# A change to a kernel

A Trainium2 kernel in raw Bass. Each change is traced through the code before it is run; then its result is given, and at the end why.

## The inputs

The reference program's inputs, by name, type and shape:

~~~text
x: float32 [1, 256, 64, 64]
L0_conv_w_qkv: float32 [768, 256]
L0_conv_w_proj: float32 [256, 256]
L0_conv_temperature: float32 [8, 1, 1]
L0_ffn_Wr: float32 [256, 8]
L0_ffn_br: float32 [8]
L0_ffn_W1: float32 [8, 256, 512]
L0_ffn_b1: float32 [8, 512]
L0_ffn_W2: float32 [8, 512, 256]
L0_ffn_b2: float32 [8, 256]
L0_ffn_gamma: float32 [256]
L0_ffn_beta: float32 [256]
L1_conv_W1: float32 [128, 256]
L1_conv_b1: float32 [128]
L1_conv_W2: float32 [128, 128]
L1_conv_b2: float32 [128]
L1_conv_Wout: float32 [256, 128]
L1_conv_bout: float32 [256]
L1_ffn_W_gat: float32 [256, 16]
L1_ffn_att_src: float32 [4, 4]
L1_ffn_att_dst: float32 [4, 4]
L1_ffn_b_gat: float32 [16]
L1_ffn_ln_gamma: float32 [16]
L1_ffn_ln_beta: float32 [16]
L1_ffn_W1: float32 [4, 256, 512]
L1_ffn_b1: float32 [4, 512]
L1_ffn_W2: float32 [4, 512, 256]
L1_ffn_b2: float32 [4, 256]
L1_ffn_edge_index: int32 [2, 1048576]
~~~

## The kernel

This version passes the check below. Parts that the changes do not touch are left out, as marked.

~~~python
import concourse.bass as bass
from concourse import mybir
from contextlib import ExitStack
F32 = mybir.dt.float32
F16 = mybir.dt.float16
I32 = mybir.dt.int32
ALU = mybir.AluOpType
ACT = mybir.ActivationFunctionType
AX = mybir.AxisListType
P = 128
C = 256
KC = C // P
N = 4096
CH = 512
NCH = N // CH
NT = N // P
HEADS = 8
DH = C // HEADS
QS, KS = 16.0, 1024.0
# ... lines 20 to 23 left out
    def sb(self, name, shape, dt=F32):
        return self.stack.enter_context(self.nc.sbuf_tensor(f"{self.stage}_{name}", shape, dt))
    def ps(self, name, shape, dt=F32):
        return self.stack.enter_context(self.nc.psum_tensor(f"{self.stage}_{name}", shape, dt))
    def sem(self, name, start=1):
        sem = self.nc.alloc_semaphore(name=f"{self.stage}_{name}")
        if start:
            self.nc.sync.sem_inc(sem, start)
        self.spent.append(sem)
        return sem
# ... lines 34 to 314 left out
def attention_stage(nc, passed, temp, qk_dram, v_dram, attn, stack_ident, den_pick):
# ... lines 316 to 320 left out
    with ExitStack() as s:
# ... lines 322 to 329 left out
        half = m.sb("half_sums", [P, 2, 2, CH])
# ... lines 331 to 334 left out
        rden = m.sb("rden", [P, 4, 1])
        ones32 = m.sb("ones32", [P, DH])
        s_ps = m.ps("s_ps", [P, 2, 2, CH])
        o_ps = m.ps("o_ps", [P, 2, CH])
        den_ps = m.ps("den_ps", [P, CH])
        t_ps = m.ps("t_ps", [P, 4, DH + 1])
        stacks_loaded = [m.sem("stacks_loaded0"), m.sem("stacks_loaded1")]
        temp_loaded, bias_ready, tneg_ready = m.sem("temp_loaded"), m.sem("bias_ready"), m.sem("tneg_ready")
        s_ready, exp_done, pv_done = m.sem("s_ready"), m.sem("exp_done"), m.sem("pv_done", start=4)
        half_done, quad_done, oct_done, den_done = m.sem("half_done", start=4), m.sem("quad_done", start=2), m.sem("oct_done"), m.sem("den_done")
        o_copied, t_ready, attn_done, rden_done = m.sem("o_copied"), m.sem("t_ready"), m.sem("attn_done"), m.sem("rden_done")
# ... lines 346 to 359 left out
        def _(pe):
            def scores(G, u, b, column):
# ... lines 362 to 373 left out
            def close(G):
                pe.wait_ge(oct_done, (G + 1) * OCTS + 1)
                for j in range(OCTS):
                    mm = nc.tensor.matmul(den_ps[32 * j:32 * j + 32], ones32[:], octs[:, j], start=True, stop=True,
                                          skip_group_check=True)
                mm.then_inc(den_done, 1)
            def turn(G, blk):
# ... lines 381 to 384 left out
                nc.tensor.matmul(t_ps[:, blk, 0:DH], oc[:, cols], stack_ident[:], start=True, stop=True,
                                 skip_group_check=True)
# ... lines 387 to 405 left out
            def after_first(hp, b, last):
# ... lines 407 to 409 left out
                G = (2 * hp + b + 1) * NCH
# ... lines 411 to 431 left out
        def _(act):
            act.wait_ge(bias_ready, 3)
            act.sem_inc(exp_done, 1)
            with act.Fori(0, HEADS) as h:
                for qc in range(NCH):
                    G = h * NCH + qc
                    for u in range(PAIRS):
# ... lines 439 to 444 left out
                        nc.scalar.activation(probs[:, w % 4, 2 * (u % 2):2 * (u % 2) + 2], s_ps[:, u % 2], ACT.Exp,
                                             bias=nbias[:, bass.ds(h, 1)], scale=1.0 / (QS * KS)).then_inc(exp_done, 1)
        @block.gpsimd
        def _(pool):
            with pool.Fori(0, HEADS) as h:
                for qc, w in [(qc, w) for qc in range(NCH) for w in range(QUADS)]:
                    G = h * NCH + qc
# ... lines 452 to 507 left out
def projection_stage(nc, x, wprojT, attn, res):
    with ExitStack() as s:
        m = Memory(nc, s, "projection")
        w = m.sb("wproj_sb", [P, KC, C])
        o_ps = m.ps("proj_ps", [P, 2, KC, CH])
        w_loaded, x_loaded = m.sem("w_loaded"), m.sem("x_loaded")
        projected, added = m.sem("projected"), m.sem("added")
# ... lines 515 to 520 left out
        def _(pe):
            pe.wait_ge(w_loaded, 17)
            with pe.Fori(0, NCH // 2) as i:
                for b in range(2):
                    n = 2 * i + b
                    pe.wait_ge(added, 2 * i + 1)
# ... lines 527 to 533 left out
        def _(dve):
            dve.wait_ge(x_loaded, 17)
            with dve.Fori(0, NCH // 2) as i:
                for b in range(2):
# ... lines 538 to 540 left out
                    dve.tensor_tensor(chunk, chunk, o_ps[:, b], ALU.add).then_inc(added, 1)
def layer_norm_stage(nc, name, src, dst, eps_value, ones_mean, col_sum=None):
    with ExitStack() as s:
# ... lines 544 to 556 left out
        def pipeline(eng, step):
            with eng.Fori(0, NCH // 2 - 1) as i:
                for b in range(2):
                    step(2 * i + b, b, True)
            for b in range(2):
                step(NCH - 2 + b, b, b == 0)
        @block.tensor
        def _(pe):
# ... lines 565 to 570 left out
            def step(n, b, following):
                if following:
                    mean(n + 1, 1 - b)
                pe.wait_ge(squared, n + 2)
                pe.wait_ge(sd_ready, n + 1)
                for k in range(KC):
                    mm = nc.tensor.matmul(var_ps[:, b], ones_mean[:], sq[:, b, k], start=k == 0, stop=k == KC - 1)
                mm.then_inc(var_ready, 1)
            mean(0, 0)
            pipeline(pe, step)
# ... lines 581 to 589 left out
        def _(act):
            act.wait_ge(eps_ready, 2)
            with act.Fori(0, NCH // 2) as i:
                for b in range(2):
# ... lines 594 to 596 left out
                    nc.scalar.activation(sd[:, b], var_ps[:, b], ACT.Sqrt, bias=eps[:]).then_inc(sd_ready, 1)
        @block.vector
        def _(dve):
            def centre(n, b):
                dve.wait_ge(mean_ready, n + 2)
                dve.wait_ge(normed, n + 1)
                dve.tensor_tensor(xc[:, b], src[:, :, bass.ds(n * CH, CH)],
                                  mean_ps[:, b:b + 1].to_broadcast([P, KC, CH]), ALU.subtract).then_inc(centred, 1)
            def step(n, b, following):
                if following:
                    centre(n + 1, 1 - b)
                dve.wait_ge(sd_ready, n + 3)
                dve.reciprocal(rstd[:, b], sd[:, b]).then_inc(rstd_ready, 1)
                dve.wait_ge(centred, n + 3)
                dve.wait_ge(rstd_ready, n + 3)
                cols = bass.ds(n * CH, CH)
                if col_sum is None:
                    dve.tensor_tensor(dst[:, :, cols], xc[:, b], rstd[:, b:b + 1].to_broadcast([P, KC, CH]), ALU.mult)\
                        .then_inc(normed, 1)
                    return
                for k in range(KC):
                    ins = dve.scalar_tensor_tensor(
                        dst[:, k, cols], xc[:, b, k], 1.0, rstd[:, b], ALU.mult, ALU.mult,
                        accum_out=sums[:, k:k + 1, bass.ds(n, 1)].rearrange("p k o -> p (k o)"))
                ins.then_inc(normed, 1)
            dve.memset(eps[:], eps_value).then_inc(eps_ready, 1)
            centre(0, 0)
            pipeline(dve, step)
            if col_sum is not None:
                dve.wait_ge(normed, NCH + 2)
                dve.reduce_sum(col_sum[:], sums[:], axis=AX.X).then_inc(normed, 1)
def routing_stage(nc, a, col_sum, top_w, top_i):
    E = 8
    CAPACITY = float(-(-N * 5 // (4 * E)))
    with ExitStack() as s:
# ... lines 632 to 640 left out
        loaded, mean_ready, logits_ready = m.sem("loaded"), m.sem("mean_ready"), m.sem("logits_ready")
        step, exp_in, exp_out, w_ready, ws_ready = (m.sem(x) for x in ("step", "exp_in", "exp_out", "w_ready", "ws_ready"))
# ... lines 643 to 657 left out
        def _(act):
            for n, (src, dst, bias, total) in enumerate(((0, 1, 1, 2), (4, 5, 5, 6), (7, 8, 9, 10))):
                act.wait_ge(exp_in, n + 2)
                w = E if n < 2 else 2
                nc.scalar.activation(row[:, dst, 0:w], row[:, src, 0:w], ACT.Exp, bias=one[:, bias:bias + 1],
                                     accum_out=one[:, total:total + 1]).then_inc(exp_out, 1)
        @block.vector
        def _(dve):
            count = [0]
            def chain(ins):
                count[0] += 1
                ins.then_inc(step, 1)
# ... lines 670 to 674 left out
            chain(dve.tensor_tensor(row[:, 0], lg_ps[:], br[:], ALU.add))
            def softmax(n, src, dst, neg, total, w):
                chain(dve.reduce_max(one[:, neg - 1:neg], row[:, src, 0:w], axis=AX.X))
                dve.tensor_scalar(one[:, neg:neg + 1], one[:, neg - 1:neg], -1.0, None, ALU.mult).then_inc(exp_in, 1)
                dve.wait_ge(exp_out, n + 2)
                chain(dve.reciprocal(one[:, total + 1:total + 2], one[:, total:total + 1]))
                return dve.tensor_scalar(row[:, dst, 0:w], row[:, dst, 0:w], one[:, total + 1:total + 2], None, ALU.mult)
            chain(softmax(0, 0, 1, 1, 2, E))
            chain(dve.tensor_scalar(row[:, 2], row[:, 1], float(N), None, ALU.mult))
            chain(dve.reciprocal(row[:, 3], row[:, 2]))
# ... lines 685 to 693 left out
def expert_stage(nc, a, xn, top_w, top_i, z):
    F = 512
    KF = F // P
    with ExitStack() as s:
        m = Memory(nc, s, "expert")
        w1 = m.sb("w1_sb", [P, 2, KC, F])
        w2 = m.sb("w2_sb", [P, 2, KF, C])
        b1 = m.sb("b1_sb", [P, 2, KF])
        b2 = m.sb("b2_sb", [P, 2, KC])
# ... lines 703 to 705 left out
        h_ps = m.ps("hidden_ps", [P, 2, CH])
        y_ps = m.ps("y_ps", [P, 2, KC, CH])
        loaded, weighted = m.sem("loaded"), m.sem("weighted")
        h_ready, h_done, y_ready, z_done = m.sem("h_ready"), m.sem("h_done"), m.sem("y_ready"), m.sem("z_done")
        block = s.enter_context(nc.Block())
        @block.sync
        def _(sp):
            for j in range(2):
                e = sp.value_load(top_i[0:1, j:j + 1], min_val=0, max_val=7)
                sp.dma_start(w1[:, j], a["w1"].rearrange("e (k p) f -> p e k f", p=P)[:, bass.ds(e, 1)]
                             .rearrange("p o k f -> p (o k) f")).then_inc(loaded, 16)
                sp.dma_start(w2[:, j], a["w2"].rearrange("e (k p) d -> p e k d", p=P)[:, bass.ds(e, 1)]
                             .rearrange("p o k d -> p (o k) d")).then_inc(loaded, 16)
                sp.dma_start(b1[:, j], a["b1"].rearrange("p (e k) -> p e k", k=KF)[:, bass.ds(e, 1)]
                             .rearrange("p o k -> p (o k)")).then_inc(loaded, 16)
                sp.dma_start(b2[:, j], a["b2"].rearrange("p (e k) -> p e k", k=KC)[:, bass.ds(e, 1)]
                             .rearrange("p o k -> p (o k)")).then_inc(loaded, 16)
        @block.tensor
        def _(pe):
            pe.wait_ge(weighted, 6)
            with pe.Fori(0, NCH // 2) as i:
                for b in range(2):
                    n = 2 * i + b
                    def out(q):
                        pe.wait_ge(h_done, 8 * n + q + 2)
                        for o in range(KC):
                            mm = nc.tensor.matmul(y_ps[:, b, o], w2[:, q // KF, q % KF, o * P:(o + 1) * P], hid[:, q % 4],
                                                  start=q == 0, stop=q == 2 * KF - 1)
                        mm.then_inc(y_ready, 1)
                    for q in range(2 * KF):
                        pe.wait_ge(h_done, 8 * n + max(q - 1, 0) + 1)
                        for k in range(KC):
                            mm = nc.tensor.matmul(h_ps[:, q % 2], w1[:, q // KF, k, (q % KF) * P:(q % KF + 1) * P],
                                                  xn[:, k, bass.ds(n * CH, CH)], start=k == 0, stop=k == KC - 1)
                        mm.then_inc(h_ready, 1)
# ... lines 741 to 747 left out
        def _(act):
            act.wait_ge(loaded, 16 * 8 + 1)
            with act.Fori(0, NCH) as n:
                for q in range(2 * KF):
                    act.wait_ge(h_ready, 8 * n + q + 2)
                    act.wait_ge(y_ready, 8 * n + max(q - 3, 0) + 1)
                    nc.scalar.activation(hid[:, q % 4], h_ps[:, q % 2], ACT.Gelu,
                                         bias=b1[:, q // KF, q % KF:q % KF + 1]).then_inc(h_done, 1)
        @block.vector
        def _(dve):
            dve.wait_ge(loaded, 16 * 8 + 1)
            for j in range(2):
                dve.tensor_scalar(w2[:, j], w2[:, j], top_w[:, j:j + 1], None, ALU.mult).then_inc(weighted, 1)
                dve.tensor_scalar(b2w[:, j], b2[:, j], top_w[:, j:j + 1], None, ALU.mult).then_inc(weighted, 1)
            dve.wait_ge(weighted, 5)
            dve.tensor_tensor(b2s[:], b2w[:, 0], b2w[:, 1], ALU.add).then_inc(weighted, 1)
            dve.wait_ge(weighted, 6)
            with dve.Fori(0, NCH // 2) as i:
                for b in range(2):
                    n = 2 * i + b
                    dve.wait_ge(y_ready, 8 * n + 8 + 1)
                    for o in range(KC):
                        ins = dve.scalar_tensor_tensor(z[:, o, bass.ds(n * CH, CH)], y_ps[:, b, o], b2s[:, o:o + 1],
                                                       xn[:, o, bass.ds(n * CH, CH)], ALU.add, ALU.add)
                    ins.then_inc(z_done, 1)
def affine_residual_stage(nc, a, zn, res):
    with ExitStack() as s:
        m = Memory(nc, s, "affine_residual")
        gb = m.sb("gamma_beta", [P, 2, KC])
        loaded, scaled, added = m.sem("loaded"), m.sem("scaled"), m.sem("added")
        block = s.enter_context(nc.Block())
        @block.sync
        def _(sp):
            sp.dma_start(gb[:, 0], a["gamma"].rearrange("p k -> p k")).then_inc(loaded, 16)
            sp.dma_start(gb[:, 1], a["beta"].rearrange("p k -> p k")).then_inc(loaded, 16)
        @block.vector
        def _(dve):
            dve.wait_ge(loaded, 33)
            with dve.Fori(0, NCH) as n:
                for o in range(KC):
                    c = bass.ds(n * CH, CH)
                    dve.tensor_scalar(zn[:, o, c], zn[:, o, c], gb[:, 0, o:o + 1], gb[:, 1, o:o + 1], ALU.mult, ALU.add)\
                        .then_inc(scaled, 1)
                    dve.wait_ge(scaled, 2 * n + o + 2)
                    dve.tensor_tensor(res[:, o, c], res[:, o, c], zn[:, o, c], ALU.add).then_inc(added, 1)
W = 64
PW = W + 4
NB6 = 6 * PW
def conv_in_stage(nc, a, cn, hpad, hT, gate, ident):
    with ExitStack() as s:
        m = Memory(nc, s, "conv_in")
        w1 = m.sb("cw1_sb", [P, KC, P])
        w2 = m.sb("cw2_sb", [P, P])
        b1 = m.sb("cb1_sb", [P, 1])
        b2 = m.sb("cb2_sb", [P, 1])
        hc = m.sb("h_chunk", [P, 2, CH])
        g0 = m.sb("gate_in", [P, 2, CH])
# ... lines 805 to 813 stand in the diff
            sp.dma_start(w1[:], a["cw1T"].rearrange("(k p) o -> p k o", p=P)).then_inc(loaded, 16)
# ... lines 815 to 838 stand in the diff
            pool.memset(hT[:, 0], 0.0).then_inc(cleared, 1)
            pool.memset(hT[:, NT + 1], 0.0).then_inc(cleared, 1)
            pool.wait_ge(cleared, 4)
# ... lines 842 to 875 stand in the diff
        wo = m.sb("wout_sb", [P, C])
        bo = m.sb("bout_sb", [P, KC])
# ... lines 878 to 889 stand in the diff
        g_ps = m.ps("gram_ps", [P, 2, CH])
        t_ps = m.ps("wT_ps", [P, 2, CH])
        s_ps = m.ps("sample_ps", [P, 4, P])
# ... lines 893 to 901 stand in the diff
            sp.dma_start(bo[:], a["cbo"]).then_inc(loaded, 16)
        @block.gpsimd
        def _(pool):
            pool.memset(mask[:], 0.0).then_inc(masked, 1)
            for dy in range(2):
                rows = mask[W * dy:W * dy + W]
                for q, (pattern, base, mult) in enumerate((
                        ([[0, 6], [1, PW]], 0, -1), ([[0, 6], [-1, PW]], 4, 1),
                        ([[1, 6], [0, PW]], -dy, 0), ([[-1, 6], [0, PW]], 4 + dy, 0))):
                    pool.wait_ge(masked, 4 * dy + q + 2)
                    pool.affine_select(out=rows, in_=rows, compare_op=ALU.is_ge, fill=-1e30, base=base,
                                       pattern=pattern, channel_multiplier=mult).then_inc(masked, 1)
            pool.wait_ge(masked, 10)
# ... lines 915 to 1006 stand in the diff
CC = 2048
SEG = 64
KEEP = 16
KEPT = EC * KEEP // SEG
LISTED = 64
TURN = 8
GATHER_SEMS = 4
HB = 256
U32 = mybir.dt.uint32
BF16 = mybir.dt.bfloat16
RMAX = bass.bass_isa.ReduceOp.max
def edge_keys_stage(nc, passed, edges, keys_dram, plan):
    e_v = edges.rearrange("t (p c) -> t p c", p=P)
    SEGS = CC // SEG
    with ExitStack() as s:
        m = Memory(nc, s, "keys")
        raw = m.sb("raw", [P, 2, 2, CC], I32)
        sp1 = m.sb("src_plus_1", [P, CC])
        kk = m.sb("key_any", [P, CC])
        kb = m.sb("key_chunk", [P, 2, CC])
        work = m.sb("key_left", [P, CC])
        cand = m.sb("packed", [P, 2, SEGS, KEEP])
        ki = m.sb("packed_int", [P, SEGS * KEEP], I32)
        ksrc = m.sb("packed_src", [P, SEGS * KEEP], I32)
        cl = m.sb("listed_from", [P, SEGS * KEEP])
        l1 = m.sb("list_part", [P, 2, KEEP])
        lc = m.sb("list_parts", [P, EC // CC, 2 * KEEP])
        lf = m.sb("list", [P, LISTED + TURN])
        held = m.sb("list_held", [P, LISTED])
        turns_i = m.sb("turns_int", [P, 2], I32)
        turns_f = m.sb("turns", [P, 1])
        left = m.sb("left_over", [P, EC // CC, 4])
        lmax = m.sb("left_max", [P, 3])
        lall = m.sb("left_all", [P, 3])
        pf = m.sb("plan_f", [P, 4])
        loaded = [m.sem("loaded0"), m.sem("loaded1")]
        step, keyed, packed, stored, done = m.sem("step"), m.sem("keyed"), m.sem("packed"), m.sem("stored"), m.sem("done")
        listed, left_ready, all_ready = m.sem("listed"), m.sem("left_ready"), m.sem("all_ready")
# ... lines 1045 to 1069 left out
        def _(dve):
            STEPS = 3 + 4 * SEGS + 4 + 4 * 2 + 1
            with dve.Fori(0, EC // CC // 2) as i:
                for b in range(2):
# ... lines 1074 to 1076 left out
                    def chain(ins):
                        at[0] += 1
                        ins.then_inc(step, 1)
# ... lines 1080 to 1082 left out
                    chain(dve.tensor_scalar(sp1[:], raw[:, b, 0], 4095, 1, ALU.min, ALU.add))
                    chain(dve.scalar_tensor_tensor(kk[:], raw[:, b, 1], 4096.0, sp1[:], ALU.mult, ALU.add))
# ... lines 1085 to 1088 left out
                    for half in range(2):
                        for g in range(SEGS):
                            ins = dve.max(cand[:, b, g, 8 * half:8 * half + 8], work[:, g * SEG:(g + 1) * SEG])
                            at[0] += 1
                            ins.then_inc(step, 1)
                        dve.wait_ge(step, base + at[0] + 1)
                        dve.sem_inc(passed, 1)
                        for g in range(SEGS):
                            part = work[:, g * SEG:(g + 1) * SEG]
                            ins = dve.match_replace(part, cand[:, b, g, 8 * half:8 * half + 8], part, 0.0)
                            at[0] += 1
                            ins.then_inc(step, 1)
# ... lines 1101 to 1103 left out
                    dve.reduce_max(left[:, bass.ds(n, 1), 0:1].rearrange("p a c -> p (a c)"), work[:], axis=AX.X).then_inc(packed, 1)
# ... lines 1105 to 1112 left out
                    chain(dve.reduce_max(left[:, bass.ds(n, 1), 1:2].rearrange("p a c -> p (a c)"), cl[:], axis=AX.X))
# ... lines 1114 to 1117 left out
            def chain(ins):
                at[0] += 1
                ins.then_inc(step, 1)
# ... lines 1121 to 1123 left out
            for r in range(LISTED // 8):
                chain(dve.max(lf[:, 8 * r:8 * r + 8], flat))
                ins = dve.match_replace(flat, lf[:, 8 * r:8 * r + 8], flat, 0.0)
                if r == LISTED // 8 - 1:
                    ins.then_inc(listed, 1)
                    dve.wait_ge(listed, 2)
                else:
                    chain(ins)
            chain(dve.tensor_scalar(held[:], lf[:, 0:LISTED], 0.0, None, ALU.is_gt))
            chain(dve.tensor_reduce(lmax[:, 2:3], held[:], AX.X, ALU.add))
            chain(dve.reduce_max(lmax[:, 0:1], left[:, :, 0:1].rearrange("p n o -> p (n o)"), axis=AX.X))
            chain(dve.reduce_max(lmax[:, 1:2], left[:, :, 1:2].rearrange("p n o -> p (n o)"), axis=AX.X))
            chain(dve.reduce_max(pf[:, 0:1], flat, axis=AX.X))
# ... lines 1137 to 1140 left out
            dve.tensor_scalar(plan[:, 0:1], pf[:, 0:1], float(-EC), float(EC), ALU.mult, ALU.add).then_inc(done, 1)
            n_fit, n_all = KEPT // HB // 2, EC // HB // 2
            dve.tensor_scalar(plan[:, 1:2], pf[:, 0:1], float(n_all - n_fit), float(n_fit), ALU.mult, ALU.add).then_inc(done, 1)
            start = float(EC + KEPT)
            dve.tensor_scalar(plan[:, 2:3], pf[:, 1:2], -start, start, ALU.mult, ALU.add).then_inc(done, 1)
            chain(dve.tensor_scalar(turns_i[:, 0:1], lall[:, 2:3], float(2 * TURN - 1), None, ALU.add))
            chain(dve.tensor_scalar(turns_i[:, 1:2], turns_i[:, 0:1], (2 * TURN).bit_length() - 1, None, ALU.arith_shift_right))
            chain(dve.tensor_scalar(turns_f[:], turns_i[:, 1:2], 1.0, None, ALU.max))
            dve.scalar_tensor_tensor(plan[:, 3:4], pf[:, 1:2], float(EC // TURN // 2), turns_f[:], ALU.mult, ALU.max)\
                .then_inc(done, 1)
def clamped_count_stage(nc, keys_dram, plan, clamped, ident):
    with ExitStack() as s:
# ... lines 1153 to 1168 left out
        o_ps = m.ps("clamped_ps", [P, NT])
        loaded = [m.sem("loaded0"), m.sem("loaded1")]
        iota_ready, step, split, hot, counted = m.sem("iota_ready"), m.sem("step"), m.sem("split"), m.sem("hot"), m.sem("counted")
# ... lines 1172 to 1185 left out
        def _(pe):
            turns = pe.value_load(plan[0:1, 1:2], min_val=KEPT // HB // 2, max_val=EC // HB // 2)
            pe.wait_ge(iota_ready, 4)
            nc.tensor.matmul(c_ps[:], zero[:], zero[:], start=True, stop=False, skip_group_check=True).then_inc(opened, 1)
            pe.wait_ge(opened, 2)
            with pe.Fori(0, turns) as i:
                for b in range(2):
                    n = 2 * i + b
                    pe.wait_ge(hot, 2 * n + 2 + 1)
                    for c in range(HB):
                        mm = nc.tensor.matmul(c_ps[:], oh[:, 0, :, c], oh[:, 1, :, c], start=False, stop=False,
                                              skip_group_check=True)
                    mm.then_inc(counted, 1)
            nc.tensor.matmul(c_ps[:], zero[:], zero[:], start=False, stop=True, skip_group_check=True).then_inc(closed, 1)
            pe.wait_ge(copied, 2)
            v = cs[:].rearrange("p (t o) -> p t o", o=2)
            for o in range(2):
                mm = nc.tensor.matmul(o_ps[64 * o:64 * o + 64], ident[0:64, 0:64], v[:, :, o], start=True, stop=True,
                                      skip_group_check=True)
            mm.then_inc(spread, 1)
        @block.vector
        def _(dve):
# ... lines 1208 to 1210 left out
            dve.tensor_copy(iota[:], iota_i[:].rearrange("p (v o) -> p v o", o=1).to_broadcast([P, 64, HB])).then_inc(iota_ready, 1)
            dve.wait_ge(iota_ready, 4)
            with dve.Fori(0, turns) as i:
                for b in range(2):
# ... lines 1215 to 1217 left out
                    def chain(ins):
                        at[0] += 1
                        ins.then_inc(step, 1)
# ... lines 1221 to 1233 left out
                    dve.tensor_tensor(hi[:], hi_i[:], push[:], ALU.add).then_inc(step, 1)
# ... lines 1235 to 1238 left out
                    for q, v in enumerate((lo, hi)):
                        dve.tensor_tensor(oh[:, q], iota[:], v[:].rearrange("p (o c) -> p o c", o=1).to_broadcast([P, 64, HB]),
# ... lines 1241 to 1244 left out
            dve.tensor_copy(clamped[:], o_ps[:]).then_inc(copied, 1)
H4 = 4
NE = 4
G20 = H4 + H4 * NE
BIG = 1e30
def node_features_stage(nc, a, xn, feat, adst, node_dram, ident):
    with ExitStack() as s:
        m = Memory(nc, s, "nodes")
        wg = m.sb("w_gat", [P, KC, 16])
        att = m.sb("att", [P, 2, 16])
        hc = m.sb("h_chunk", [16, 2, CH])
        prod = m.sb("products", [P, NT, 16])
        h_ps = m.ps("h_ps", [16, 2, CH])
        t_ps = m.ps("hT_ps", [P, NT, 16])
        loaded, h_ready, h_done, t_ready = m.sem("loaded"), m.sem("h_ready"), m.sem("h_done"), m.sem("t_ready")
        step, feat_ready, stored = m.sem("step"), m.sem("feat_ready"), m.sem("stored")
        block = s.enter_context(nc.Block())
        @block.sync
        def _(sp):
            sp.dma_start(wg[:], a["wgat"].rearrange("(k p) o -> p k o", p=P)).then_inc(loaded, 16)
            sp.dma_start(att[:, 0], a["att_src"].rearrange("(a n) -> a n", a=1).to_broadcast([P, 16])).then_inc(loaded, 16)
            sp.dma_start(att[:, 1], a["att_dst"].rearrange("(a n) -> a n", a=1).to_broadcast([P, 16])).then_inc(loaded, 16)
# ... lines 1267 to 1270 left out
        def _(pe):
            pe.wait_ge(loaded, 49)
            for n in range(NCH):
                b = n % 2
                if n >= 2:
                    pe.wait_ge(h_done, n - 1 + 1)
                for k in range(KC):
                    mm = nc.tensor.matmul(h_ps[:, b], wg[:, k], xn[:, k, n * CH:(n + 1) * CH], start=k == 0, stop=k == KC - 1)
                mm.then_inc(h_ready, 1)
                pe.wait_ge(h_done, n + 2)
                for j in range(4):
                    mm = nc.tensor.transpose(t_ps[:, 4 * n + j], hc[:, b, j * P:(j + 1) * P], ident[0:16, 0:16])
                mm.then_inc(t_ready, 1)
        @block.scalar
        def _(act):
            for n in range(NCH):
                act.wait_ge(h_ready, n + 2)
                if n >= 2:
                    act.wait_ge(t_ready, n - 1 + 1)
                nc.scalar.activation(hc[:, n % 2], h_ps[:, n % 2], ACT.Copy).then_inc(h_done, 1)
        @block.vector
        def _(dve):
            at = [0]
            def chain(ins):
                at[0] += 1
                ins.then_inc(step, 1)
                dve.wait_ge(step, at[0] + 1)
            dve.wait_ge(loaded, 49)
            dve.wait_ge(t_ready, NCH + 1)
# ... lines 1300 to 1305 left out
def edge_max_stage(nc, passed, keys_dram, plan, feat, node_dram, shift, table, iota128, iota32, ident):
    NX = TURN * (1 + H4)
    with ExitStack() as s:
# ... lines 1309 to 1316 left out
        val = m.sb("masked", [P, H4, P])
# ... lines 1318 to 1328 left out
        s_ps = m.ps("scatter_ps", [P, 2, CH])
        loaded = [m.sem("loaded0"), m.sem("loaded1")]
        gathered = [[m.sem(f"gathered{b}{g}", 0) for g in range(GATHER_SEMS)] for b in range(2)]
        shift_in, shift_out, ready = m.sem("shift_in"), m.sem("shift_out"), m.sem("ready")
        step, decoded, x_ready, xT_ready, xT_done = (m.sem(q) for q in ("step", "decoded", "x_ready", "xT_ready", "xT_done"))
        d_ready, d_done, a_ready, masked = (m.sem(q) for q in ("d_ready", "d_done", "a_ready", "masked"))
# ... lines 1335 to 1389 left out
        def _(act):
            turns = act.value_load(plan[0:1, 3:4], min_val=1, max_val=EC // TURN // 2)
            with act.Fori(0, turns) as i:
                for b in range(2):
# ... lines 1394 to 1398 left out
                    for g in range(2):
                        half = slice(g * TURN // 2, (g + 1) * TURN // 2)
# ... lines 1401 to 1408 left out
        def _(dve):
# ... lines 1410 to 1426 left out
            with dve.Fori(0, turns) as i:
                for b in range(2):
# ... lines 1429 to 1442 left out
                    for c in range(TURN):
# ... lines 1444 to 1447 left out
                        dve.scalar_tensor_tensor(junk[:], dbc[:, c], d, lower[:], ALU.is_equal, ALU.mult,
                                                 accum_out=first[:, c:c + 1]).then_inc(step, 1)
# ... lines 1450 to 1530 left out
        last_ready, step, mx_ready, stored = m.sem("last_ready"), m.sem("step"), m.sem("mx_ready"), m.sem("stored")
# ... lines 1532 to 1563 left out
def edge_sum_stage(nc, passed, keys_dram, plan, node_dram, max_dram, sums, iota128, iota32):
    W5 = 1 + NE
    with ExitStack() as s:
# ... lines 1567 to 1578 left out
        s_ps = m.ps("sums_ps", [P, 2, CH])
        HALF = NT // 2 * H4 * W5
        loaded = [m.sem("loaded0"), m.sem("loaded1")]
        gathered = [[m.sem(f"gathered{b}{g}", 0) for g in range(GATHER_SEMS)] for b in range(2)]
        step, decoded, x_ready, e_ready, msg_ready = (m.sem(q) for q in ("step", "decoded", "x_ready", "e_ready", "msg_ready"))
# ... lines 1584 to 1695 left out
        sc = m.sb("scores", [P, NT, NE])
        rank = m.sb("rank", [P, NE, NT])
        beat = m.sb("beats", [P, NT])
        t_ps = m.ps("gT_ps", [NE, 2, 4, P])
        loaded, step, z_ready, e_ready = m.sem("loaded"), m.sem("step"), m.sem("z_ready"), m.sem("e_ready")
        var_ready, sd_ready, sc_ready, sm_ready = (m.sem(q) for q in ("var_ready", "sd_ready", "sc_ready", "sm_ready"))
        gates_ready, t_ready, t_done = m.sem("gates_ready"), m.sem("t_ready"), m.sem("t_done")
# ... lines 1703 to 1788 left out
def gated_expert_stage(nc, passed, a, xn, gT, res, out, ident):
    F = 512
    KF = F // P
    with ExitStack() as s:
        m = Memory(nc, s, "moe")
        w1 = m.sb("w1_sb", [P, NE, KC, F])
        w2 = m.sb("w2_sb", [P, NE, KF, C])
        b1 = m.sb("b1_sb", [P, NE, KF])
        b2 = m.sb("b2_sb", [NE, C])
# ... lines 1798 to 1800 left out
        h_ps = m.ps("hidden_ps", [P, 2, CH])
        g_ps = m.ps("gate_ps", [P, CH])
        y_ps = m.ps("y_ps", [P, 2, KC, CH])
        loaded, g_ready, g_done = m.sem("loaded"), m.sem("g_ready"), m.sem("g_done")
        h_ready, h_done, gated, y_ready = m.sem("h_ready"), m.sem("h_done"), m.sem("gated"), m.sem("y_ready")
        added, stored = m.sem("added"), m.sem("stored")
# ... lines 1807 to 1881 left out
def program(nc, a, out, stop=None):
    with ExitStack() as s:
# ... lines 1884 to 1888 left out
        ident = m.sb("ident", [P, P])
# ... lines 1890 to 1910 left out
        with nc.sbuf_tensor("attn", [P, KC, 16, C], F32) as attn:
# ... lines 1912 to 1916 left out
        with nc.sbuf_tensor("normed", [P, KC, N], F32) as xn:
            layer_norm_stage(nc, "ln_ffn", res, xn, 1e-5, ones_mean, col_sum)
            routing_stage(nc, a, col_sum, top_w, top_i)
            with nc.sbuf_tensor("expert_sum", [P, KC, N], F32) as z:
# ... lines 1921 to 1923 left out
        with nc.sbuf_tensor("h_padded", [P, PW * PW], F32) as hpad, \
                nc.sbuf_tensor("h_transposed", [P, NT + 2, P], F32) as hT, \
                nc.sbuf_tensor("gate", [P, N], F32) as gate:
            with nc.sbuf_tensor("conv_normed", [P, KC, N], F32) as cn:
# ... lines 1928 to 1931 left out
        with nc.sbuf_tensor("graph_normed", [P, KC, N], F32) as xn, ExitStack() as gs:
# ... lines 1933 to 1939 left out
            mx = g.sb("mx", [P, NT, 2 * H4])
# ... lines 1941 to 1965 left out
        sem = Memory(nc, s, "load").sem("load_sem")
# ... lines 1967 to 2011 left out
~~~

## The check

Each version is built for the chip and then run in the instruction-level simulator with its race detector on. The run must end, and the outputs must be finite and agree with the reference within bounds. A version can fail by a data race, a semaphore race, a deadlock, NaN or inf, wrong values, a read of memory that it has not written, or a refusal by the build. The simulator fills memory that was never written with NaN and refuses most reads of bytes that still belong to an earlier tile.

## Change 1, to the kernel above

~~~diff
--- before.py
+++ after.py
@@ -805,9 +805,10 @@
         h_ps = m.ps("h_ps", [P, 2, CH])
         g_ps = m.ps("g_ps", [P, 2, CH])
         t_ps = m.ps("t_ps", [P, 2, 4, P])
-        loaded, cleared, h_ready, h_done = m.sem("loaded"), m.sem("cleared"), m.sem("h_ready"), m.sem("h_done")
-        padded, g_ready, relu_done, gate_done = m.sem("padded"), m.sem("g_ready"), m.sem("relu_done"), m.sem("gate_done")
-        t_ready, t_done = m.sem("t_ready"), m.sem("t_done")
+        loaded, cleared, h_ready, h_done = m.sem("loaded"), m.sem("cleared"), m.sem("h_ready"), m.sem("h_done", start=2)
+        padded, g_ready = m.sem("padded", start=2), m.sem("g_ready")
+        relu_done, gate_done = m.sem("relu_done", start=2), m.sem("gate_done", start=2)
+        t_ready, t_done = m.sem("t_ready", start=2), m.sem("t_done", start=2)
         block = s.enter_context(nc.Block())
         @block.sync
         def _(sp):
@@ -815,24 +816,33 @@
             sp.dma_start(w2[:], a["cw2T"]).then_inc(loaded, 16)
             sp.dma_start(b1[:], a["cb1"]).then_inc(loaded, 16)
             sp.dma_start(b2[:], a["cb2"]).then_inc(loaded, 16)
+        def pipeline(eng, step):
+            with eng.Fori(0, NCH // 2 - 1) as i:
+                for b in range(2):
+                    step(2 * i + b, b, True)
+            for b in range(2):
+                step(NCH - 2 + b, b, b == 0)
         @block.tensor
         def _(pe):
+            def h_of(n, b):
+                pe.wait_ge(h_done, n + 1)
+                for k in range(KC):
+                    mm = nc.tensor.matmul(h_ps[:, b], w1[:, k], cn[:, k, bass.ds(n * CH, CH)],
+                                          start=k == 0, stop=k == KC - 1)
+                mm.then_inc(h_ready, 1)
+            def step(n, b, following):
+                if following:
+                    h_of(n + 1, 1 - b)
+                pe.wait_ge(h_done, n + 3)
+                pe.wait_ge(relu_done, n + 1)
+                nc.tensor.matmul(g_ps[:, b], w2[:], hc[:, b], start=True, stop=True).then_inc(g_ready, 1)
+                pe.wait_ge(t_done, n + 1)
+                for j in range(4):
+                    mm = nc.tensor.transpose(t_ps[:, b, j], hc[:, b, j * P:(j + 1) * P], ident[:])
+                mm.then_inc(t_ready, 1)
             pe.wait_ge(loaded, 65)
-            with pe.Fori(0, NCH // 2) as i:
-                for b in range(2):
-                    n = 2 * i + b
-                    pe.wait_ge(h_done, 2 * i + 1)
-                    for k in range(KC):
-                        mm = nc.tensor.matmul(h_ps[:, b], w1[:, k], cn[:, k, bass.ds(n * CH, CH)],
-                                              start=k == 0, stop=k == KC - 1)
-                    mm.then_inc(h_ready, 1)
-                    pe.wait_ge(h_done, n + 2)
-                    pe.wait_ge(relu_done, 2 * i + 1)
-                    nc.tensor.matmul(g_ps[:, b], w2[:], hc[:, b], start=True, stop=True).then_inc(g_ready, 1)
-                    pe.wait_ge(t_done, 2 * i + 1)
-                    for j in range(4):
-                        mm = nc.tensor.transpose(t_ps[:, b, j], hc[:, b, j * P:(j + 1) * P], ident[:])
-                    mm.then_inc(t_ready, 1)
+            h_of(0, 0)
+            pipeline(pe, step)
         @block.gpsimd
         def _(pool):
             pool.memset(hpad[:], 0.0).then_inc(cleared, 1)
@@ -842,34 +852,35 @@
             with pool.Fori(0, NCH // 2) as i:
                 for b in range(2):
                     n = 2 * i + b
-                    pool.wait_ge(h_done, n + 2)
+                    pool.wait_ge(h_done, n + 3)
                     pool.tensor_copy(hpad[:].rearrange("p (y x) -> p y x", x=PW)[:, bass.ds(8 * n + 2, 8), 2:2 + W],
                                      hc[:, b].rearrange("p (y x) -> p y x", x=W)).then_inc(padded, 1)
         @block.scalar
         def _(act):
-            act.wait_ge(loaded, 65)
+            act.wait_ge(cleared, 4)
             with act.Fori(0, NCH // 2) as i:
                 for b in range(2):
                     n = 2 * i + b
-                    act.wait_ge(h_ready, n + 2)
-                    act.wait_ge(padded, 2 * i + 1)
-                    act.wait_ge(t_ready, 2 * i + 1)
-                    nc.scalar.activation(hc[:, b], h_ps[:, b], ACT.Identity, bias=b1[:]).then_inc(h_done, 1)
-                    act.wait_ge(loaded, 65)
-                    act.wait_ge(relu_done, n + 2)
+                    act.wait_ge(relu_done, n + 3)
                     nc.scalar.activation(gate[:, bass.ds(n * CH, CH)], g0[:, b], ACT.Sigmoid).then_inc(gate_done, 1)
+                    act.wait_ge(t_ready, n + 3)
+                    nc.scalar.activation(hT[:, bass.ds(4 * n + 1, 4)], t_ps[:, b], ACT.Copy).then_inc(t_done, 1)
         @block.vector
         def _(dve):
+            def biased(n, b):
+                dve.wait_ge(h_ready, n + 2)
+                dve.wait_ge(padded, n + 1)
+                dve.wait_ge(t_ready, n + 1)
+                dve.tensor_scalar(hc[:, b], h_ps[:, b], b1[:], None, ALU.add).then_inc(h_done, 1)
+            def step(n, b, following):
+                if following:
+                    biased(n + 1, 1 - b)
+                dve.wait_ge(g_ready, n + 2)
+                dve.wait_ge(gate_done, n + 1)
+                dve.tensor_scalar(g0[:, b], g_ps[:, b], b2[:], 0.0, ALU.add, ALU.max).then_inc(relu_done, 1)
             dve.wait_ge(loaded, 65)
-            dve.wait_ge(cleared, 4)
-            with dve.Fori(0, NCH // 2) as i:
-                for b in range(2):
-                    n = 2 * i + b
-                    dve.wait_ge(g_ready, n + 2)
-                    dve.wait_ge(gate_done, 2 * i + 1)
-                    dve.tensor_scalar(g0[:, b], g_ps[:, b], b2[:], 0.0, ALU.add, ALU.max).then_inc(relu_done, 1)
-                    dve.wait_ge(t_ready, n + 2)
-                    dve.tensor_copy(hT[:, bass.ds(4 * n + 1, 4)], t_ps[:, b]).then_inc(t_done, 1)
+            biased(0, 0)
+            pipeline(dve, step)
 def conv_out_stage(nc, a, hpad, hT, gate, res, ident):
     with ExitStack() as s:
         m = Memory(nc, s, "conv_out")
@@ -878,12 +889,12 @@
         mask = m.sb("mask", [P, 6, PW])
         hc = m.sb("h_chunk", [P, 2, 4, P])
         hw = m.sb("hT_window", [P, 2, 6, P])
-        sc = m.sb("scores", [P, 2, NB6])
+        sc = m.sb("scores", [P, 2, 2, NB6])
         mx = m.sb("score_max", [P, 2])
-        nmx = m.sb("neg_max", [P, 2])
-        ex = m.sb("exps", [P, 2, 6, PW])
-        den = m.sb("dens", [P, 2])
-        rden = m.sb("rdens", [P, 2])
+        nmx = m.sb("neg_max", [P, 2, 2])
+        ex = m.sb("exps", [P, 2, 2, 6, PW])
+        den = m.sb("dens", [P, 2, 2])
+        rden = m.sb("rdens", [P, 2, 2])
         an = m.sb("weights", [P, 2, 6 * W])
         aT = m.sb("weightsT", [P, 2, 3, P])
         att = m.sb("gated", [P, CH])
@@ -893,9 +904,24 @@
         o_ps = m.ps("out_ps", [P, KC, CH])
         loaded, masked, staged = m.sem("loaded"), m.sem("masked"), m.sem("staged")
         gram_ready, sc_ready, max_ready, nmax_ready = (m.sem(x) for x in ("gram_ready", "sc_ready", "max_ready", "nmax_ready"))
-        ex_ready, rden_ready, an_ready, t_ready = (m.sem(x) for x in ("ex_ready", "rden_ready", "an_ready", "t_ready"))
-        aT_ready, s_ready, att_ready, o_ready, added = (m.sem(x) for x in ("aT_ready", "s_ready", "att_ready", "o_ready", "added"))
+        ex_ready, an_ready = m.sem("ex_ready", start=2), m.sem("an_ready", start=2)
+        rden_ready, t_ready = m.sem("rden_ready"), m.sem("t_ready")
+        s_ready = m.sem("s_ready", start=2)
+        aT_ready, att_ready, o_ready, added = (m.sem(x) for x in ("aT_ready", "att_ready", "o_ready", "added"))
         block = s.enter_context(nc.Block())
+        def pipeline(eng, step):
+            for half in range(2):
+                step(0, 0, half)
+            with eng.Fori(0, NCH // 2 - 1) as i:
+                for o in range(2):
+                    for half in range(2):
+                        step(2 * i + 1 + o, 1 - o, half)
+            for half in range(2):
+                step(NCH - 1, 1, half)
+        def is_first(n, half):
+            return isinstance(n, int) and n == 0 and half == 0
+        def is_last(n, half):
+            return isinstance(n, int) and n == NCH - 1 and half == 1
         @block.sync
         def _(sp):
             sp.dma_start(wo[:], a["cwoT"]).then_inc(loaded, 16)
@@ -915,92 +941,116 @@
             with pool.Fori(0, NCH // 2) as i:
                 for b in range(2):
                     n = 2 * i + b
-                    pool.wait_ge(s_ready, 2 * i + 1)
+                    pool.wait_ge(s_ready, n + 1)
                     pool.tensor_copy(hc[:, b].rearrange("p t (y x) -> p (t y) x", x=W),
                                      hpad[:].rearrange("p (y x) -> p y x", x=PW)[:, bass.ds(8 * n + 2, 8), 2:2 + W])\
                         .then_inc(staged, 1)
                     pool.tensor_copy(hw[:, b], hT[:, bass.ds(4 * n, 6)]).then_inc(staged, 1)
         @block.tensor
         def _(pe):
+            def gram(n, b, half):
+                pe.wait_ge(staged, 2 * n + 2 + 1)
+                pe.wait_ge(sc_ready, 2 * n + half + 1)
+                for j in range(2):
+                    t = 2 * half + j
+                    mm = nc.tensor.matmul(g_ps[:, j, 0:NB6], hc[:, b, t],
+                                          hpad[:, bass.ds((8 * n + 2 * t) * PW, NB6)], start=True, stop=True)
+                mm.then_inc(gram_ready, 1)
+            def out(n):
+                pe.wait_ge(att_ready, n + 2)
+                pe.wait_ge(added, n + 1)
+                for o in range(KC):
+                    mm = nc.tensor.matmul(o_ps[:, o], wo[:, o * P:(o + 1) * P], att[:], start=True, stop=True)
+                mm.then_inc(o_ready, 1)
+            def step(n, b, half):
+                H = 2 * n + half
+                if not is_last(n, half):
+                    gram(n + half, (b + half) % 2, 1 - half)
+                if half == 0 and not is_first(n, half):
+                    out(n - 1)
+                pe.wait_ge(an_ready, H + 3)
+                pe.wait_ge(aT_ready, H + 1)
+                for j in range(2):
+                    for q in range(3):
+                        mm = nc.tensor.transpose(t_ps[:, j, q * P:(q + 1) * P], an[:, j, q * P:(q + 1) * P], ident[:])
+                mm.then_inc(t_ready, 1)
+                pe.wait_ge(aT_ready, H + 2)
+                if half == 0:
+                    pe.wait_ge(att_ready, n + 1)
+                for j in range(2):
+                    t = 2 * half + j
+                    for q in range(3):
+                        mm = nc.tensor.matmul(s_ps[:, t], hw[:, b, t + q], aT[:, j, q], start=q == 0, stop=q == 2,
+                                              skip_group_check=True)
+                if half == 1:
+                    mm.then_inc(s_ready, 1)
             pe.wait_ge(loaded, 33)
-            with pe.Fori(0, NCH // 2) as i:
-                for b in range(2):
-                    n = 2 * i + b
-                    for half in range(2):
-                        H = 2 * n + half
-                        pe.wait_ge(staged, 2 * n + 2 + 1)
-                        pe.wait_ge(sc_ready, H + 1)
-                        for j in range(2):
-                            t = 2 * half + j
-                            mm = nc.tensor.matmul(g_ps[:, j, 0:NB6], hc[:, b, t],
-                                                  hpad[:, bass.ds((8 * n + 2 * t) * PW, NB6)], start=True, stop=True)
-                        mm.then_inc(gram_ready, 1)
-                        pe.wait_ge(an_ready, H + 2)
-                        pe.wait_ge(aT_ready, H + 1)
-                        for j in range(2):
-                            for q in range(3):
-                                mm = nc.tensor.transpose(t_ps[:, j, q * P:(q + 1) * P], an[:, j, q * P:(q + 1) * P], ident[:])
-                        mm.then_inc(t_ready, 1)
-                        pe.wait_ge(aT_ready, H + 2)
-                        if half == 0:
-                            pe.wait_ge(att_ready, n + 1)
-                        for j in range(2):
-                            t = 2 * half + j
-                            for q in range(3):
-                                mm = nc.tensor.matmul(s_ps[:, t], hw[:, b, t + q], aT[:, j, q], start=q == 0, stop=q == 2,
-                                                      skip_group_check=True)
-                        if half == 1:
-                            mm.then_inc(s_ready, 1)
-                    pe.wait_ge(att_ready, n + 2)
-                    pe.wait_ge(added, n + 1)
-                    for o in range(KC):
-                        mm = nc.tensor.matmul(o_ps[:, o], wo[:, o * P:(o + 1) * P], att[:], start=True, stop=True)
-                    mm.then_inc(o_ready, 1)
+            gram(0, 0, 0)
+            pipeline(pe, step)
+            out(NCH - 1)
         @block.scalar
         def _(act):
-            with act.Fori(0, 2 * NCH) as H:
+            def exps(H, hb):
                 act.wait_ge(nmax_ready, H + 2)
                 act.wait_ge(an_ready, H + 1)
                 for j in range(2):
-                    e = nc.scalar.activation(ex[:, j].rearrange("p y x -> p (y x)"), sc[:, j], ACT.Exp,
-                                             bias=nmx[:, j:j + 1], accum_out=den[:, j:j + 1])
+                    e = nc.scalar.activation(ex[:, hb, j].rearrange("p y x -> p (y x)"), sc[:, hb, j], ACT.Exp,
+                                             bias=nmx[:, hb, j:j + 1], accum_out=den[:, hb, j:j + 1])
                 e.then_inc(ex_ready, 1)
+            def step(n, b, half):
+                H = 2 * n + half
+                if not is_last(n, half):
+                    exps(H + 1, 1 - half)
                 act.wait_ge(t_ready, H + 2)
                 nc.scalar.activation(aT[:].rearrange("p j q c -> p j (q c)"), t_ps[:, :, 0:3 * P], ACT.Copy)\
                     .then_inc(aT_ready, 1)
+            exps(0, 0)
+            pipeline(act, step)
         @block.vector
         def _(dve):
-            dve.wait_ge(masked, 10)
-            dve.wait_ge(loaded, 33)
-            with dve.Fori(0, NCH) as n:
-                for half in range(2):
-                    H = 2 * n + half
-                    dve.wait_ge(gram_ready, H + 2)
-                    dve.wait_ge(ex_ready, H + 1)
-                    dve.scalar_tensor_tensor(sc[:], g_ps[:, :, 0:NB6], float(P) ** -0.5,
-                                             mask[:].rearrange("p y x -> p (y x)").rearrange("p (o z) -> p o z", o=1)
-                                             .to_broadcast([P, 2, NB6]), ALU.mult, ALU.add).then_inc(sc_ready, 1)
-                    dve.wait_ge(sc_ready, H + 2)
-                    dve.reduce_max(mx[:], sc[:], axis=AX.X).then_inc(max_ready, 1)
-                    dve.wait_ge(max_ready, H + 2)
-                    dve.tensor_scalar(nmx[:], mx[:], -1.0, None, ALU.mult).then_inc(nmax_ready, 1)
-                    dve.wait_ge(ex_ready, H + 2)
-                    dve.reciprocal(rden[:], den[:]).then_inc(rden_ready, 1)
-                    dve.wait_ge(rden_ready, H + 2)
-                    dve.wait_ge(t_ready, H + 1)
-                    for j in range(2):
-                        ins = dve.tensor_scalar(an[:, j].rearrange("p (y x) -> p y x", x=W), ex[:, j, :, 2:2 + W],
-                                                rden[:, j:j + 1], None, ALU.mult)
-                    ins.then_inc(an_ready, 1)
-                dve.wait_ge(s_ready, n + 2)
+            def score(H, hb):
+                dve.wait_ge(gram_ready, H + 2)
+                dve.wait_ge(ex_ready, H + 1)
+                dve.scalar_tensor_tensor(sc[:, hb], g_ps[:, :, 0:NB6], float(P) ** -0.5,
+                                         mask[:].rearrange("p y x -> p (y x)").rearrange("p (o z) -> p o z", o=1)
+                                         .to_broadcast([P, 2, NB6]), ALU.mult, ALU.add).then_inc(sc_ready, 1)
+                dve.wait_ge(sc_ready, H + 2)
+                dve.reduce_max(mx[:], sc[:, hb], axis=AX.X).then_inc(max_ready, 1)
+                dve.wait_ge(max_ready, H + 2)
+                dve.tensor_scalar(nmx[:, hb], mx[:], -1.0, None, ALU.mult).then_inc(nmax_ready, 1)
+            def gated(n):
+                dve.wait_ge(s_ready, n + 3)
                 dve.wait_ge(o_ready, n + 1)
                 dve.tensor_tensor(att[:], s_ps[:].rearrange("p t x -> p (t x)"), gate[:, bass.ds(n * CH, CH)], ALU.mult)\
                     .then_inc(att_ready, 1)
+            def add(n):
                 dve.wait_ge(o_ready, n + 2)
                 for o in range(KC):
                     c = res[:, o, bass.ds(n * CH, CH)]
                     ins = dve.scalar_tensor_tensor(c, o_ps[:, o], bo[:, o:o + 1], c, ALU.add, ALU.add)
                 ins.then_inc(added, 1)
+            def step(n, b, half):
+                H = 2 * n + half
+                if half == 0 and not is_first(n, half):
+                    gated(n - 1)
+                if not is_last(n, half):
+                    score(H + 1, 1 - half)
+                dve.wait_ge(ex_ready, H + 3)
+                dve.reciprocal(rden[:, half], den[:, half]).then_inc(rden_ready, 1)
+                dve.wait_ge(rden_ready, H + 2)
+                dve.wait_ge(t_ready, H + 1)
+                for j in range(2):
+                    ins = dve.tensor_scalar(an[:, j].rearrange("p (y x) -> p y x", x=W), ex[:, half, j, :, 2:2 + W],
+                                            rden[:, half, j:j + 1], None, ALU.mult)
+                ins.then_inc(an_ready, 1)
+                if half == 0 and not is_first(n, half):
+                    add(n - 1)
+            dve.wait_ge(masked, 10)
+            dve.wait_ge(loaded, 33)
+            score(0, 0)
+            pipeline(dve, step)
+            gated(NCH - 1)
+            add(NCH - 1)
 EDGES = 1048576
 EC = EDGES // P
 BITS = 12
~~~

### Trace

1. Hunks in order.
- conv_in semaphores: `h_done`, `padded`, `relu_done`, `gate_done`, `t_ready` and `t_done` now start at 2.
- conv_in PE: `h_of(n + 1)` runs ahead of chunk n. It touches `h_ps`, `g_ps`, `t_ps` and `hc`.
- conv_in Pool: the wait becomes `h_done, n + 3`.
- conv_in ACT: the Identity goes; the `hT` copy from `t_ps` arrives.
- conv_in DVE: the bias add into `hc` arrives; the `hT` copy leaves.
- conv_out buffers: `sc`, `nmx`, `ex`, `den` and `rden` gain a half index.
- conv_out semaphores: `ex_ready`, `an_ready` and `s_ready` start at 2.
- conv_out PE, ACT, DVE: skewed pipelines with `gram`, `out`, `exps`, `score`, `gated` and `add`; the Pool wait becomes `s_ready, n + 1`.

2. conv_in PE against `h_ps`. `h_of(n)` waits `h_done >= n + 1`; with start 2 that is n-1 increments, so `biased(n-2)` has read the same bank. n=0 and n=1 ask for 1 and 2, met by the start. In the loop, n=3 asks for 4, meaning `biased(0)` and `biased(1)` are done. At n=7 it asks for 8: six increments, so `biased(5)` is done. Each of the six 2 KiB slices of `h_ps`, `g_ps` and `t_ps` is a bank of its own, so the chunk written ahead lands in the other bank.

3. Can `hc[:, b]` be overwritten while still read? `biased(n)` waits `padded, n + 1` and `t_ready, n + 1`, both with start 2: the Pool copy and the transposes of n-2. The g matmul of n-2 was issued before those transposes, and the Trainium skill's TensorE page says MATMULs start and complete in program order, so its read is covered too. The consumers wait `h_done, n + 3`, which is n+1 increments. At n=7 that is 10 = 2 + 8. No gap.

4. conv_in `g_ps`, `g0`, `t_ps`. PE waits `relu_done, n + 1` and `t_done, n + 1`: the n-2 readers are finished. DVE's relu waits `g_ready, n + 2` (start 1) and `gate_done, n + 1` (the n-2 sigmoid). ACT waits `relu_done, n + 3` and `t_ready, n + 3`, both n+1 increments. `act.wait_ge(cleared, 4)` is three memsets plus one; ACT no longer reads `b1`, and DVE waits `loaded, 65` before both biases. `hT` columns 4n+1 to 4n+4 for n=0..7 cover 1 to 32, and the memsets cover 0 and 33.

5. Does conv_in stall? PE: h0, h1, then g0 on `h_done >= 3`, given by `biased(0)`. DVE: `biased(0)`, `biased(1)` (t_ready 2, padded 2 from the start), then relu 0. DVE's `biased(2)` asks `t_ready >= 3`, from PE's step 0, whose transposes need only `t_done >= 1`. PE's step 1 runs `h_of(2)` on `h_done >= 3`. For t2, PE asks `t_done >= 3`, from ACT's chunk 0 copy, which follows relu 0. The tail is `step(6, 0, True)` and `step(7, 1, False)`, which issues no h8. The chain moves.

6. New operands in conv_in: ACT reads PSUM and writes fp32 SBUF; DVE reads PSUM with `b1[:]`, a [P,1] scalar. Both engines may read PSUM, and Pool touches only SBUF.

7. conv_out indices. The pipeline gives (0,0), then n = 2i+1+o with b = 1-o: 1 gets 1, 2 gets 0, up to 6 gets 0, then (7,1). `gram(n + half, (b + half) % 2, 1 - half)` yields (n,b,1), then (n+1,1-b,0), which is H+1. `is_first` and `is_last` require an int, and the loop covers only n=1..6, so symbolic n is correctly neither. The largest `hpad` slice is (56+6)*68+408 = 4624 = 68*68, in bounds.

8. `g_ps` in conv_out is not doubled. Is it rewritten under DVE? `gram` for H waits `sc_ready, 2 * n + half + 1`, H increments: score(H-1) has read it. `score(H)` waits `gram_ready, H + 2`. One side at a time.

9. `sc`, `nmx` and `ex` by parity. `score(H)` waits `ex_ready, H + 1`, start 2: exps(H-2) has read that `sc` and `nmx` half. `exps(H)` waits `an_ready, H + 1`: an(H-2) has read that `ex` half, and the reciprocal of `den` came before it. `reciprocal` waits `ex_ready, H + 3`, so exps(H) is done; through its wait, an(H-2) has also finished with `rden[:, half]`. `rden_ready, H + 2` orders the read back.

10. `mx` stays single. score(H) rewrites it after `-mx` of H-1 was read, and no wait names that `nmax_ready`. Is the pair ordered? Between them DVE waits `sc_ready, H + 2`, the increment of the STT of H, issued after that read. The VectorE queue is strict FIFO and, by the Trainium skill's VectorE page, the next op starts after the pipe empties unless it is not held; here the read is of the same engine's earlier instruction and the wait is on a later one's completion. The write to `mx` therefore follows. The RAW pairs `sc` to `mx` to `nmx` each have their own wait.

11. `an`, `t_ps`, `aT`. DVE writes `an` after `t_ready, H + 1`: transposes H-1 done. PE waits `an_ready, H + 3` (H+1 increments) and `aT_ready, H + 1` (ACT has read `t_ps` of H-1). ACT overwrites `aT` after `t_ready, H + 2`; those transposes follow the sample matmuls of H-1 in PE order, so `aT` is free.

12. `s_ps`, `att`, `o_ps`. PE's half 0 of chunk n waits `att_ready, n + 1`: gated(n-1) has read the bank. Half 1 has no reader before `s_ready`. The four groups run one after another, so a later `start` clears bits of finished columns only. `gated(n)` waits `s_ready, n + 3` and `o_ready, n + 1`; `out(n)` waits `att_ready, n + 2` and `added, n + 1`; `add(n)` waits `o_ready, n + 2`. Pool waits `s_ready, n + 1`: s(n-2) done, and the grams of n-2 precede it, so `hc` and `hw` are free.

13. Cycle check at n=1, H=2. PE's step(0,1) issued gram 2; chunk 1 is staged on `s_ready >= 2`, the start. PE step(1,0): gram 3 needs score(2), done in DVE's step(0,1). `out(0)` needs gated(0), first in DVE's step(1,0), which needs s(0) from PE's step(0,1). DVE then does score(3) from gram 3, `an(2)` from exps(2), which ACT issued in its step 1, then add(0) after `out(0)`. PE transposes 2; ACT's step 2 first does exps(3), needing score(3) and an(1), then copies. At the end `gated(7)` asks `s_ready >= 10` = 2+8, and `out(7)` asks `added >= 8`: add(6), in DVE's step(7,0). No cycle.

14. Space grows by about 6.4 KiB in conv_out's `sc` and `ex`; its buffers total roughly 34 KiB beside `res`, `hpad`, `hT` and `gate`, well under the limit on the printed names. PSUM stays at seven banks.

15. Weighing: no fault was met. The riskiest new access is the rewrite of `mx`, closed by `dve.wait_ge(sc_ready, H + 2)` standing after the earlier reader on the same queue. What remains open is register or builder pressure from the larger loop bodies. The forecast is a pass.

Verdict before the run: it passes the check (chance of passing: 88 in 100).

### Result

The version passed the check.

## Why change 1 passed

A near version failed with a data race:

~~~text
RaceCondition: Single-core race (core 0)
WRITE(conv_out_rdens) without proper synchronization with prior op READ(conv_out_rdens) which is DVE instruction #1939, but this WRITE is only synchronized with DVE instructions through #1938.
Prior Instruction I-11364 : DVE TensorScalarPtr wait:S[conv_out_t_ready]>=15 out=[dt.float32@conv_out_weights_set:[[768, 128], [1, 384]]] in=[dt.float32@conv_out_exps_set+2:[[1632, 128], [68, 6], [1, 64]], dt.float32@conv_out_rdens_set:[[2, 128], [1, 1]]] op0=AluOpType.mult reverse0=False op1=AluOpType.bypass reverse1=False apply_transpose=False is_tensor_scalar_addr=False is_scalar_tensor_tensor=False is_tensor_tensor_scan=False negate_second_output=False 
[cut]
~~~

From that version to this one:

~~~diff
--- before.py
+++ after.py
@@ -895,5 +895,5 @@
         ex = m.sb("exps", [P, 2, 2, 6, PW])
         den = m.sb("dens", [P, 2, 2])
-        rden = m.sb("rdens", [P, 2])
+        rden = m.sb("rdens", [P, 2, 2])
         an = m.sb("weights", [P, 2, 6 * W])
         aT = m.sb("weightsT", [P, 2, 3, P])
@@ -1037,10 +1037,10 @@
                     score(H + 1, 1 - half)
                 dve.wait_ge(ex_ready, H + 3)
-                dve.reciprocal(rden[:], den[:, half]).then_inc(rden_ready, 1)
+                dve.reciprocal(rden[:, half], den[:, half]).then_inc(rden_ready, 1)
                 dve.wait_ge(rden_ready, H + 2)
                 dve.wait_ge(t_ready, H + 1)
                 for j in range(2):
                     ins = dve.tensor_scalar(an[:, j].rearrange("p (y x) -> p y x", x=W), ex[:, half, j, :, 2:2 + W],
-                                            rden[:, j:j + 1], None, ALU.mult)
+                                            rden[:, half, j:j + 1], None, ALU.mult)
                 ins.then_inc(an_ready, 1)
                 if half == 0 and not is_first(n, half):
~~~

The tightest reuse is `rden`: after the first ones, each reciprocal overwrites values that an earlier `an` product read. For most H, `score(H + 1, 1 - half)` stands between the two. Its wait on `sc_ready` is met by a DVE instruction issued after the product, so it covers the reader. In the last step, H = 15, `is_last` removes that score. Between the product of H = 14 and that reciprocal DVE waits only twice. In `add(6)` it waits `o_ready` >= 8, for `out(6)`, which PE issued before it waited for an(14). Then comes `dve.wait_ge(ex_ready, H + 3)`, 18: that means exps(15), whose `an_ready` wait of 16 (start 2) proves products only through an(13).

The near version had one `rden` for both halves, so the reciprocal of H = 15 overwrote what an(14) read. The message fits: the prior read waits `conv_out_t_ready` >= 15, so H = 14, and `exps_set+2` makes it the j = 0 product. It is DVE #1939; #1938 is likely the reciprocal of H = 14, whose `rden_ready` DVE waited on. The write's own line is cut, but the only reciprocal into `rden` after an(14) is that of H = 15.

Here `rden[:, half]` makes the last reader an(13), which that wait does prove. The rule behind the message, for two DVE compute instructions: the write needs a wait or an explicit drain covering the prior read, even on one engine. The first-reported race is gone; the simulator pass settles nothing about the chip.

The trace in hindsight. The forecast was right. Step 9 decided it: "through its wait, an(H-2) has also finished with `rden[:, half]`", exactly what the split buffer needs. It did not notice that the last step, lacking a score, is the only one that needs the split.

Step 10 is false in "no wait names that `nmax_ready`": ACT's `exps` has `act.wait_ge(nmax_ready, H + 2)`. It is DVE's `score(H)` that has no wait of its own on it. The wait that the step then rests on, `dve.wait_ge(sc_ready, H + 2)`, does cover the `mx` reader, as that STT was issued after it.

Step 15 is wrong to call the rewrite of `mx` a new access: the old code already rewrote one `mx` behind the same `dve.wait_ge(sc_ready, H + 2)`, and the reuse of `rden` at H = 15 was the tighter one. The result settles that step's doubt about the build.

To carry over. When a software pipeline peels its last step and drops the run-ahead call, check which same-engine buffer reuses were ordered only by waits inside that call, and recount what the remaining wait proves for a single buffer and for one split by half.
